# A change to a kernel

A Trainium2 kernel in raw Bass. Each change is traced through the code before it is run; then its result is given, and at the end why.

## The inputs

From the reference program:

~~~python
kernel_name = 'mk_prb_d1_jaxref_r4_a9d5df'
~~~

The reference program's inputs, by name, type and shape:

~~~text
L0_attn_x: float32 [8, 512, 256]
L0_attn_ln1_g: float32 [256]
L0_attn_ln1_b: float32 [256]
L0_attn_ln2_g: float32 [256]
L0_attn_ln2_b: float32 [256]
L0_attn_att_time_mix: float32 [1, 1, 256]
L0_attn_att_combined_mix: float32 [1, 1, 256]
L0_attn_time_decay: float32 [256]
L0_attn_time_first: float32 [256]
L0_attn_Wk: float32 [256, 256]
L0_attn_Wv: float32 [256, 256]
L0_attn_Wr: float32 [256, 256]
L0_attn_Wo: float32 [256, 256]
L0_attn_ffn_time_mix: float32 [1, 1, 256]
L0_attn_ffn_combined_mix: float32 [1, 1, 256]
L0_attn_Fk: float32 [1024, 256]
L0_attn_Fv: float32 [256, 1024]
L0_attn_Fr: float32 [256, 256]
L0_ffn_norm_weight: float32 [256]
L0_ffn_router_weight: float32 [16, 256]
L0_ffn_router_bias: float32 [16]
L0_ffn_fc1_weight: float32 [16, 1024, 256]
L0_ffn_fc1_bias: float32 [16, 1024]
L0_ffn_fc2_weight: float32 [16, 256, 1024]
L0_ffn_fc2_bias: float32 [16, 256]
~~~

## The kernel

This version passes the check below. Parts that the changes do not touch are left out, as marked.

~~~python
import numpy as np
import concourse.bass as bass
from concourse import mybir
from contextlib import ExitStack
F32, F32R, BF16, I32 = mybir.dt.float32, mybir.dt.float32r, mybir.dt.bfloat16, mybir.dt.int32
U32 = mybir.dt.uint32
ALU, ACT, AX = mybir.AluOpType, mybir.ActivationFunctionType, mybir.AxisListType
P = 128
NSEQ, T, C = 8, 512, 256
N = NSEQ * T
CC = C // P
TT = T // P
NT = N // P
H = 4 * C
HF = H // P
E, F, CAP = 16, 1024, N // 16
FF = F // P
HALVES = CAP // P
SEG = P // E
ROW = C + E
# ... lines 21 to 24 left out
DVE_PASS = 39
(LN1_G, LN1_B, LN2_G, LN2_B, TM1, CM1, TM2, CM2, DECAY, FIRST, NORM_W) = range(11)
# ... lines 27 to 32 left out
def build(nc, x, params, w_proj, w_fk, w_fv, router_w, router_b, fc1, fc1_b, fc2, fc2_b, const, bits_i, bits_f, out):
    rows = nc.dram_tensor("token_rows", (N, ROW), F32).ap()
# ... lines 35 to 37 left out
    with ctx:
        def sb(name, shape, dt=F32):
            return ctx.enter_context(nc.sbuf_tensor(name, shape, dt))
        def sem(name):
            return ctx.enter_context(nc.semaphore(name))
        prm = sb("prm", [P, 11, CC])
# ... lines 44 to 47 left out
        shift1 = sb("shift1", [P, CC])
        shift2 = sb("shift2", [P, CC])
# ... lines 50 to 61 left out
        idx = sb("idx", [P, 2 * E], U32)
        stat = sb("stat", [P, 10, NT])
        st = sb("st", [P, NT, 6])
        st2 = sb("st2", [P, TT, 6])
# ... lines 66 to 87 stand in the diff
            at[0] += n
            assert at[0] <= ARENA, at[0]
            return arena[:, at[0] - n:at[0]]
# ... lines 91 to 97 stand in the diff
        xres, obuf = (take(TT * C).rearrange("p (j c) -> p j c", j=TT) for _ in range(2))
        z2 = x4T.rearrange("p c t -> p (c t)").rearrange("p (j c) -> p j c", j=TT)
        at[0] = 0
        xall = take(NT * C)
# ... lines 102 to 108 stand in the diff
        lt, ex, pt, pm, mt = (take(NT * E) for _ in range(5))
        ph_i, pl_i = (take(NT * E).bitcast(I32) for _ in range(2))
        ph, pl = (take(NT * E // 2).bitcast(BF16) for _ in range(2))
# ... lines 112 to 118 stand in the diff
        idf = take(32).rearrange("p (g k) -> p g k", g=2)
        idr = take(P)[0:2 * E]
        at[0] = 0
        w1 = [zT[:, 0:2048].rearrange("p (c f) -> p c f", c=CC), zT[:, 4096:6144].rearrange("p (c f) -> p c f", c=CC)]
# ... lines 123 to 141 stand in the diff
        z_ready, zT_psum, zT_ready = sem("z_ready"), sem("zT_psum"), sem("zT_ready")
        lg_psum, lg_ready = sem("lg_psum"), sem("lg_ready")
        z_stored = [sem("z_stored0"), sem("z_stored1")]
        lg_stored = [sem("lg_stored0"), sem("lg_stored1")]
        xsel_in = sem("xsel_in")
        x1_ready, u1_ready, xm1_ready, u1_used = sem("x1_ready"), sem("u1_ready"), sem("xm1_ready"), sem("u1_used")
        k_done, r_done, v_done = sem("k_done"), sem("r_done"), sem("v_done")
        ek_ready, th_ready, v_used, th_used = sem("ek_ready"), sem("th_ready"), sem("v_used"), sem("th_used")
# ... lines 150 to 157 stand in the diff
        xres_in, out_stored = sem("xres_in"), sem("out_stored")
        cnt_ready, total_done = sem("cnt_ready"), sem("total_done")
        tok_psum, exp_ready, gates_ready, gates_stored = (sem(n) for n in (
            "tok_psum", "exp_ready", "gates_ready", "gates_stored"))
        sub_ready = sem("sub_ready")
        tail_cnt, tail_psum, onehots_ready, ids_psum = (sem(n) for n in (
            "tail_cnt", "tail_psum", "onehots_ready", "ids_psum"))
# ... lines 165 to 174 stand in the diff
            nc.tensor.matmul(o, wh, xl, start=False, stop=False)
            return nc.tensor.matmul(o, wl, xh, start=False, stop=stop)
        class Chain:
            def __init__(self, eng, s, per_round=()):
                self.eng, self.s, self.base, self.n = eng, s, 0, 0
                self.per_round = list(per_round)
            def step(self, ins):
                self.n += 1
                return ins.then_inc(self.s, 1)
            def join(self, behind=0):
                self.eng.wait_ge(self.s, self.base + (self.n - behind))
            def link(self, ins):
                self.step(ins)
                self.join()
                return ins
            def begin(self):
                self.start, self.base, self.n = self.base + self.n, 0, 0
                self.per, self.i = self.per_round.pop(0), 0
            def round(self, i):
                assert self.i == 0 or self.n == self.per, (self.n, self.per)
                self.base, self.n, self.i = self.start + i * self.per, 0, 1
            def end(self, rounds):
                assert self.n == self.per, (self.n, self.per)
                self.base, self.n = self.start + rounds * self.per, 0
        def after(eng, signal, value):
            if not (isinstance(value, int) and value <= 0):
                eng.wait_ge(signal, value)
        def tell(eng, ins, signal, value):
            ins.then_inc(signal, 1)
            eng.wait_ge(signal, value)
# ... lines 205 to 212 left out
        def pairs(eng, chain, n, body):
            chain.begin()
            for k in range(2):
                chain.round(k)
                body(k, k, True)
            with eng.Fori(1, n // 2) as j:
                for k in range(2):
# ... lines 220 to 225 stand in the diff
            x_t = x.rearrange("(g t p) c -> g p t c", g=4, p=P)
            sp.dma_start(cst[:, :], const).then_inc(const_in, 16)
            sp.dma_start(prm[:, :, :], params).then_inc(const_in, 16)
            for g in range(4):
                sp.dma_start(xall[:, g * 2048:(g + 1) * 2048].rearrange("p (t c) -> p t c", c=C), x_t[g]).then_inc(x_in[g], 16)
            sp.dma_start(rw[:, :, :], router_w).then_inc(router_in, 16)
            sp.dma_start(rb[:, :], router_b).then_inc(router_in, 16)
            sp.dma_start(bit_i[:, :], bits_i).then_inc(router_in, 16)
# ... lines 234 to 240 stand in the diff
                    sp.wait_ge(z_ready, 2 * j + k + 1)
                    sp.dma_start(z_rows[bass.ds(2 * j + k, 1), :, :, 0:C].rearrange("b p j r -> (b p) j r"), zst[k]).then_inc(z_stored[k], 16)
                    sp.wait_ge(lg_ready, 2 * j + k + 1)
                    sp.dma_start(logit_rows[bass.ds(2 * j + k, 1), :, :].rearrange("b e t -> (b e) t"), lgs[k]).then_inc(lg_stored[k], 16)
            for k in range(2):
                sp.wait_ge(lg_stored[k], 16 * NSEQ // 2)
                sp.wait_ge(z_stored[k], 16 * NSEQ // 2)
# ... lines 248 to 252 left out
            with sp.Fori(0, NSEQ - 1) as b:
                sp.wait_ge(out_ready, b + 1)
                sp.dma_start(out_b[bass.ds(b, 1), :, :, :].rearrange("b p j c -> (b p) j c"), obuf).then_inc(out_stored, 16)
                sp.wait_ge(out_stored, 16 * (b + 1))
                sp.dma_start(xres, x_b[bass.ds(b + 1, 1), :, :, :].rearrange("b p j c -> (b p) j c")).then_inc(xres_in, 16)
# ... lines 258 to 266 stand in the diff
            for q in range(TT):
                sp.dma_start(gate_rows[:, q, :, C:ROW],
                             gates[:, q * SEG * E:(q + 1) * SEG * E].rearrange("p (s e) -> p s e", e=E)).then_inc(gates_stored, 16)
            sp.wait_ge(ids_ready, 1)
            ids_v = index_rows.rearrange("(g e) (h l) -> (e h) g l", g=2, l=16)
            for g in range(2):
                sp.dma_start(ids_v[:, g, :], idf[:, g, :]).then_inc(ids_stored, 16)
# ... lines 274 to 331 stand in the diff
            ch.link(A.activation(decay[:, :], decay[:, :], ACT.Exp, scale=-1.0))
            A.activation(first[:, :], prm[:, FIRST, :], ACT.Exp).then_inc(mixing_ready, 1)
            act.wait_ge(router_in, 64)
            def stage_a(b, k, early):
                pair = (K_, V_)[k]
                act.wait_ge(zT_psum, b + 1)
                A.activation(zT_c[:, :, bass.ds(b * T, T)], pair[:, :, :], ACT.Copy).then_inc(zT_ready, 1)
# ... lines 339 to 341 left out
                A.activation(lgs[k], R_[0:E, k, :], ACT.Identity, bias=rb[:, 0:1]).then_inc(lg_ready, 1)
            pairs(act, ch, NSEQ, stage_a)
            def mix_in(b, k):
                for c in range(CC):
                    ch.step(A.activation(x1p[k][:, c, 1:T + 1], zT_c[:, c, bass.ds(b * T, T)], ACT.Identity,
# ... lines 347 to 353 stand in the diff
                A.activation(ek, ek, ACT.Exp).then_inc(ek_ready, 1)
                act.wait_ge(r_done, b + 1)
                after(act, y_ready, b)
                A.activation(th, R_[:, :, :], ACT.Tanh, scale=0.5).then_inc(th_ready, 1)
            def ffn(b):
                act.wait_ge(fr_done, b + 1)
                A.activation(thf, R_[:, :, :], ACT.Tanh, scale=0.5).then_inc(thf_ready, 1)
# ... lines 361 to 372 stand in the diff
                for j in range(TT):
                    last = A.activation(z2[:, j, :], K_[:, j // 2, (j % 2) * C:(j % 2 + 1) * C], ACT.Identity,
                                        scale=sm[:, 5, j:j + 1], bias=sm[:, 6, j:j + 1])
                last.then_inc(z2_ready, 1)
                act.wait_ge(z2T_done, b + 1)
                after(act, x4_ready, b)
                for c in range(CC):
                    last = A.activation(x3p[:, c, 1:T + 1], V_[:, c, :], ACT.Identity,
                                        scale=prm[:, LN2_G, c:c + 1], bias=prm[:, LN2_B, c:c + 1])
                last.then_inc(x3_ready, 1)
# ... lines 383 to 389 stand in the diff
            attention(0)
            mix_in(1, 1)
            norm2(0)
            def one(b, k):
                attention(b)
                last_one = isinstance(b, int)
                if not last_one:
                    act.wait_ge(x2_ready, b)
                    act.wait_ge(xm1_ready, b + 1)
                    mix_in(b + 1, 1 - k)
                ffn(b - 1)
                norm2(b)
            passes(act, ch, one)
# ... lines 403 to 427 stand in the diff
            M = nc.tensor
            pe.wait_ge(const_in, 32)
            def stage_a(b, k, early):
                pair = (K_, V_)[k]
                pe.wait_ge(z_ready, b + 1)
                if not early:
                    pe.wait_ge(zT_ready, b - 1)
                for j in range(TT):
                    for c in range(CC):
                        last = M.transpose(pair[:, c, j * P:(j + 1) * P], zst[k][:, j, c * P:(c + 1) * P], ident)
                last.then_inc(zT_psum, 1)
# ... lines 439 to 443 left out
                for c in range(CC):
                    last = M.matmul(R_[0:E, k, :], rwn[:, c, :], zT_c[:, c, bass.ds(b * T, T)], start=(c == 0), stop=(c == CC - 1))
                last.then_inc(lg_psum, 1)
# ... lines 447 to 451 left out
            def project(w, out_pair, sig):
                for m in range(CC):
                    for c in range(CC):
                        o = slice(m * P, (m + 1) * P)
                        last = product3(out_pair[:, m, :], wproj_h[:, w, c, o], wproj_l[:, w, c, o],
                                        *(v[:, c, :] for v in ((y_h, y_l) if w == 3 else (xm2_h, xm2_l) if w == 4 else (xm1_h, xm1_l))),
                                        start=(c == 0), stop=(c == CC - 1))
                last.then_inc(sig, 1)
            def kvr(b):
                pe.wait_ge(xm1_ready, b + 1)
                after(pe, z2_ready, b)
                project(0, K_, k_done)
                project(2, R_, r_done)
# ... lines 465 to 474 stand in the diff
                    pe.wait_ge(th_ready, b + 2)
                project(4, R_, fr_done)
                for f in range(HF):
                    if f >= 2:
                        pe.wait_ge(relu_done, b * HF + f - 1)
                    elif search and f == 0:
                        pe.wait_ge(ek_ready, b + 2)
                    for c in range(CC):
                        o = slice(f * P, (f + 1) * P)
                        last = product3(K_[:, f % 2, :], wfk_h[:, c, o], wfk_l[:, c, o], xm2_h[:, c, :], xm2_l[:, c, :],
                                        start=(c == 0), stop=(c == CC - 1))
                    last.then_inc(fk_done, 1)
                    if search and f % 2 == 0:
                        step_total(b, f // 2)
                    if f >= 2:
                        hidden_out(b, f - 2)
# ... lines 491 to 497 stand in the diff
                    total().then_inc(total_done, 1)
            def attention_out(b):
                pe.wait_ge(y_ready, b + 1)
                project(3, V_, wo_done)
            def to_tokens(pair, src, sig):
                for j in range(TT):
                    for c in range(CC):
                        last = M.transpose(pair[:, j // 2, (j % 2) * C + c * P:(j % 2) * C + (c + 1) * P],
                                           src[:, c, j * P:(j + 1) * P], ident)
                last.then_inc(sig, 1)
            def x4_tokens(b):
                pe.wait_ge(x4_ready, b + 1)
                pe.wait_ge(thf_ready, b + 1)
                to_tokens(R_, x4T, x4tok)
            def norm2(b):
# ... lines 513 to 516 left out
                for c in range(CC):
                    for j in range(TT):
                        last = M.transpose(V_[:, c, j * P:(j + 1) * P], z2[:, j, c * P:(c + 1) * P], ident)
                last.then_inc(z2T_done, 1)
# ... lines 521 to 533 left out
            for q in range(TT):
                last = M.transpose(K_[:, 0, q * P:(q + 1) * P], xsel[:, q * P:(q + 1) * P], ident)
            last.then_inc(tok_psum, 1)
            pe.wait_ge(tail_cnt, 1)
            M.matmul(V_[:, 0, 0:2], cst[:, BLOCK:BLOCK + P], cnt[:, 0:2], start=True, stop=True)
            M.matmul(V_[:, 0, 4:6], cst[:, TRI:TRI + P], cnt[:, 0:2], start=True, stop=True).then_inc(tail_psum, 1)
            pe.wait_ge(tail_cnt, 2)
            M.matmul(V_[:, 0, 0:1], cst[:, TRI:TRI + P], cnt[:, 0:1], start=True, stop=True).then_inc(tail_psum, 1)
            pe.wait_ge(tail_cnt, 3)
            for q in range(TT):
                last = M.transpose(V_[:, 1, q * P:(q + 1) * P], pos[:, q * P:(q + 1) * P], ident)
            last.then_inc(tail_psum, 1)
            pe.wait_ge(onehots_ready, 1)
            for n in range(NT):
                for g in range(2):
                    lo, hi = (n * E + g * 8) * 16, (n * E + g * 8 + 8) * 16
                    last = M.matmul(O_[:, g, 0:256], onehot[:, lo:hi], place[:, 2 * lo:2 * hi], start=(n == 0), stop=(n == NT - 1))
# ... lines 551 to 592 stand in the diff
                dve.wait_ge(x_in[g], 16)
                for t in range(8 * g, 8 * g + 8):
                    ins = V.bn_stats(st[:, t, :], xall[:, t * C:(t + 1) * C])
            ch.link(ins)
            def moments(s, mean, dif, m2, var, tmp):
                ch.step(V.tensor_tensor(mean, s[:, :, 1], s[:, :, 4], ALU.add))
# ... lines 599 to 604 left out
            V.tensor_scalar(stat[:, 3, :], stat[:, 7, :], EPS, None, ALU.add).then_inc(var_ready, 1)
# ... lines 606 to 608 left out
            V.tensor_scalar(stat[:, 5, :], stat[:, 8, :], EPS, None, ALU.add).then_inc(var2_ready, 1)
# ... lines 610 to 614 left out
            for c in range(CC):
                ins = V.tensor_scalar(rwn[:, c, :], rw[:, c, :], prm[:, NORM_W, c:c + 1], None, ALU.mult)
            ins.then_inc(rwn_ready, 1)
# ... lines 618 to 620 left out
            def stage_a(b, k, early):
# ... lines 622 to 624 left out
                for j in range(TT):
                    t = b * TT + j
                    ins = V.tensor_scalar(zst[k][:, j, :], xall[:, bass.ds(t * C, C)], stat[:, 8, bass.ds(t, 1)],
                                          stat[:, 9, bass.ds(t, 1)], ALU.mult, ALU.add)
                ins.then_inc(z_ready, 1)
            pairs(dve, ch, NSEQ, stage_a)
            dve.wait_ge(proj_in, 16)
            ch.link(V.tensor_scalar(raw_proj[:, 3, :, :], raw_proj[:, 3, :, :], 0.5, None, ALU.mult))
            ch.link(V.tensor_copy(wproj_h[:, :, :, :], raw_proj))
            ch.step(V.tensor_tensor(wproj_l[:, :, :, :], raw_proj, wproj_h[:, :, :, :].bitcast(F32), ALU.subtract))
            dve.wait_ge(fk_in, 16)
# ... lines 636 to 642 stand in the diff
                dve.wait_ge(lg_stored[k], 8 * NSEQ)
            for v in (*x1p, x3p):
# ... lines 645 to 647 left out
            tell(dve, V.memset(bp[:, :, 0:1], 0.0), arena_b, 1)
            dve.wait_ge(xsel_in, 16)
            V.tensor_scalar(junk[:, :], xsel[:, :], 0.0, None, ALU.is_ge, ALU.add, accum_out=cnt[:, 0:1]).then_inc(cnt_ready, 1)
# ... lines 651 to 665 left out
            def mix(b, src, u, shift, cm, hi, lo, ready):
                ch.step(V.scalar_tensor_tensor(xm[:, 0, :], src[:, 0, 0:T], shift[:, 0:1], u[:, 0, :], ALU.mult, ALU.add))
                ch.link(V.scalar_tensor_tensor(xm[:, 1, :], src[:, 1, 0:T], shift[:, 1:2], u[:, 1, :], ALU.mult, ALU.add))
                ch.link(V.scalar_tensor_tensor(xm[:, 1, :], src[:, 1, 2:T + 2], prm[:, cm, 1:2], xm[:, 1, :], ALU.mult, ALU.add))
                ch.link(V.tensor_copy(hi[:, :, :], xm))
                tell(dve, V.tensor_tensor(lo[:, :, :], xm, hi[:, :, :].bitcast(F32), ALU.subtract), ready, b + 1)
            def wkv(b, search):
                dve.wait_ge(k_done, b + 1)
                V.tensor_scalar(ek, K_[:, :, :], K_CLAMP, None, ALU.min).then_inc(clamp_ready, 1)
# ... lines 675 to 704 left out
                after(dve, wo_done, b)
                ch.link(V.tensor_copy(y_h[:, :, :], kv))
                if search:
                    decide(b, 4)
# ... lines 709 to 717 stand in the diff
            def ffn_out(b):
                dve.wait_ge(x4tok, b + 1)
                dve.wait_ge(xres_in, 16 * b + 16)
                tell(dve, V.tensor_tensor(obuf.rearrange("p (a j) c -> p a (j c)", a=2), R_[:, :, :],
                                        xres.rearrange("p (a j) c -> p a (j c)", a=2), ALU.add), out_ready, b + 1)
# ... lines 723 to 725 left out
            def norm2(b):
                dve.wait_ge(x2tok, b + 1)
                after(dve, z2_ready, b)
                for j in range(TT):
                    ins = V.bn_stats(st2[:, j, :], K_[:, j // 2, (j % 2) * C:(j % 2 + 1) * C])
                ch.link(ins)
                moments(st2, sm[:, 0, :], sm[:, 1, :], sm[:, 2, :], sm[:, 3, :], sm[:, 7, :])
                V.tensor_scalar(sm[:, 4, :], sm[:, 3, :], EPS, None, ALU.add).then_inc(v2_ready, 1)
                dve.wait_ge(r2_ready, b + 1)
# ... lines 735 to 741 stand in the diff
            mix1(1, 1)
            residual1(0, 0)
# ... lines 744 to 761 left out
            dve.wait_ge(out_stored, 16 * NSEQ)
# ... lines 763 to 809 left out
            tell(dve, V.tensor_scalar(place_v[:, :, 0, :], place_v[:, :, 0, :], cst[:, PCOL:PCOL + 1], None, ALU.mult), onehots_ready, 1)
            dve.wait_ge(ids_psum, 1)
            for g in range(2):
                ch.link(V.tensor_tensor(diag, O_[:, g, 0:256].rearrange("p (e k) -> p e k", e=8),
                                        cst[:, DIAG:DIAG + 8].unsqueeze(2).to_broadcast([P, 8, 32]), ALU.mult))
                ch.link(V.tensor_reduce(ids[:, g, :], diag.rearrange("p e k -> p k e"), AX.X, ALU.add))
# ... lines 816 to 832 stand in the diff
    A = {k: np.asarray(v) for k, v in inputs.items()}
    a = {k[len("L0_attn_"):]: v for k, v in A.items() if k.startswith("L0_attn_")}
    m = {k[len("L0_ffn_"):]: v for k, v in A.items() if k.startswith("L0_ffn_")}
# ... lines 836 to 879 left out
~~~

## The check

Each version is built for the chip and then run in the instruction-level simulator with its race detector on. The run must end, and the outputs must be finite and agree with the reference within bounds. A version can fail by a data race, a semaphore race, a deadlock, NaN or inf, wrong values, a read of memory that it has not written, or a refusal by the build. The simulator fills memory that was never written with NaN and refuses most reads of bytes that still belong to an earlier tile.

## Change 1, to the kernel above

~~~diff
--- before.py
+++ after.py
@@ -66,22 +66,27 @@
         sm = sb("sm", [P, 8, TT])
         negh = sb("negh", [P, NT])
         junk = sb("junk", [P, T], BF16)
-        hr = [sb(f"hr{i}", [P, T]) for i in range(2)]
-        wproj_h = sb("wproj_h", [P, 5, CC, C], F32R)
-        wproj_l = sb("wproj_l", [P, 5, CC, C], F32R)
-        wfk_h = sb("wfk_h", [P, CC, H], F32R)
-        wfk_l = sb("wfk_l", [P, CC, H], F32R)
-        xm1_h = sb("xm1_h", [P, CC, T], F32R)
-        xm1_l = sb("xm1_l", [P, CC, T], F32R)
-        xm2_h = sb("xm2_h", [P, CC, T], F32R)
-        xm2_l = sb("xm2_l", [P, CC, T], F32R)
-        y_h = sb("y_h", [P, CC, T], F32R)
-        y_l = sb("y_l", [P, CC, T], F32R)
-        wfv = sb("wfv", [P, HF, C])
+        hr, h32 = ([sb(f"{n}{i}", [P, T]) for i in range(2)] for n in ("hr", "h"))
+        ROUNDED = 22528
+        rounded = sb("rounded", [P, ROUNDED], F32R)
+        taken = [0]
+        def round_take(n):
+            taken[0] += n
+            assert taken[0] <= ROUNDED, taken[0]
+            return rounded[:, taken[0] - n:taken[0]]
+        wproj_h, wproj_l = (round_take(5 * CC * C).rearrange("p (w c o) -> p w c o", w=5, c=CC) for _ in range(2))
+        wfk_h, wfk_l = (round_take(CC * H).rearrange("p (c o) -> p c o", c=CC) for _ in range(2))
+        wfv_h, wfv_l = (round_take(HF * C).rearrange("p (f o) -> p f o", f=HF) for _ in range(2))
+        xm1_h, xm1_l, xm2_h, xm2_l, y_h, y_l = (round_take(CC * T).rearrange("p (c t) -> p c t", c=CC) for _ in range(6))
+        h_h, h_l = ([round_take(T) for _ in range(3)] for _ in range(2))
+        taken[0] = 0
+        w1_h, w1_l = ([round_take(CC * F).rearrange("p (c f) -> p c f", c=CC) for _ in range(2)] for _ in range(2))
+        w2_h, w2_l = ([round_take(FF * C).rearrange("p (f d) -> p f d", f=FF) for _ in range(2)] for _ in range(2))
+        xe_h, xe_l = ([round_take(CC * CAP).rearrange("p (c n) -> p c n", c=CC) for _ in range(2)] for _ in range(2))
+        he_h, he_l = ([round_take(2 * CAP).rearrange("p (i n) -> p i n", i=2) for _ in range(FF // 2)] for _ in range(2))
         zT = sb("zT", [P, CC * N])
         zT_c = zT[:, :].rearrange("p (c n) -> p c n", c=CC)
-        hid = sb("hid", [P, HF, T])
-        ARENA = 19340
+        ARENA = 17200
         arena = sb("arena", [P, ARENA])
         at = [0]
         def take(n):
@@ -91,7 +96,8 @@
         x1p = [take(CC * (T + 2)).rearrange("p (c t) -> p c t", c=CC) for _ in range(2)]
         def chunks():
             return take(CC * T).rearrange("p (c t) -> p c t", c=CC)
-        u1, u2, xm, ek, th, kv, num, den, x2T, thf, x4T = (chunks() for _ in range(11))
+        u, xm, ek, th, kv, num, den, thf, x4T = (chunks() for _ in range(9))
+        x2T = kv
         ap = take(CC * (T + 1)).rearrange("p (c t) -> p c t", c=CC)
         bp = take(CC * (T + 1)).rearrange("p (c t) -> p c t", c=CC)
         x3p = take(CC * (T + 2)).rearrange("p (c t) -> p c t", c=CC)
@@ -102,7 +108,8 @@
         zst = [take(TT * C).rearrange("p (j c) -> p j c", j=TT) for _ in range(2)]
         raw_proj = take(5 * CC * C).rearrange("p (w c o) -> p w c o", w=5, c=CC)
         raw_fk = take(CC * H).rearrange("p (c o) -> p c o", c=CC)
-        lgs = [take(T)[0:E] for _ in range(2)]
+        raw_fv = take(HF * C).rearrange("p (f o) -> p f o", f=HF)
+        lgs = [hr[k][0:E, :] for k in range(2)]
         at[0] = 0
         gt, eq, eqpre, mask, pre, pos = (take(T) for _ in range(6))
         ones = take(T)
@@ -112,7 +119,7 @@
         smx = take(4 * NT).rearrange("p (k n) -> p k n", k=4)
         iota_b = take(8).bitcast(BF16)
         tile_b = take(NT // 2).bitcast(BF16)
-        onehot = hid[:, :, :].rearrange("p f t -> p (f t)").bitcast(BF16)
+        onehot = zT[:, 4096:8192].bitcast(BF16)
         place = take(NT * E * 16).bitcast(BF16)
         diag = take(2 * P).rearrange("p (e k) -> p e k", e=8)
         ids = take(2 * 32).rearrange("p (g k) -> p g k", g=2)
@@ -123,19 +130,21 @@
         w2 = [zT[:, 2048:4096].rearrange("p (f d) -> p f d", f=FF), zT[:, 6144:8192].rearrange("p (f d) -> p f d", f=FF)]
         xe = [take(HALVES * ROW).rearrange("p (h r) -> p h r", h=HALVES) for _ in range(2)]
         xeT = [take(CC * CAP).rearrange("p (c n) -> p c n", c=CC) for _ in range(2)]
-        he = [take(FF * CAP).rearrange("p (f n) -> p f n", f=FF) for _ in range(2)]
-        ye = [take(HALVES * C).rearrange("p (h d) -> p h d", h=HALVES) for _ in range(2)]
+        he = [take(2 * CAP).rearrange("p (i n) -> p i n", i=2) for _ in range(2)]
+        ye = take(HALVES * C).rearrange("p (h d) -> p h d", h=HALVES)
         yg = [take(HALVES * C).rearrange("p (h d) -> p h d", h=HALVES) for _ in range(2)]
         b2 = [take(C) for _ in range(2)]
         b1f = take(E * FF)
         b1 = b1f.rearrange("p (e f) -> p e f", e=E)
-        idx2 = sb("idx2", [P, 2, 2], U32)
+        gate = take(2 * HALVES).rearrange("p (k h) -> p k h", k=2)
+        idx_g = sb("idx_g", [P, 2, HALVES], U32)
+        idx_s = sb("idx_s", [P, 2, HALVES], U32)
         ps = [ctx.enter_context(nc.psum_tensor(f"pair{i}", [P, 2, T], F32)) for i in range(4)]
         K_, V_, R_, O_ = ps
         const_in, proj_in, fk_in, fv_in, router_in, b1_in = (sem(n) for n in (
             "const_in", "proj_in", "fk_in", "fv_in", "router_in", "b1_in"))
         x_in = [sem(f"x_in{g}") for g in range(4)]
-        dve_done, act_done, pool_done = sem("dve_done"), sem("act_done"), sem("pool_done")
+        dve_done, act_done = sem("dve_done"), sem("act_done")
         zero_done, var_ready, rstd_ready, var2_ready, rstd2_ready = (sem(n) for n in (
             "zero_done", "var_ready", "rstd_ready", "var2_ready", "rstd2_ready"))
         arena_b, mixing_ready = sem("arena_b"), sem("mixing_ready")
@@ -150,8 +159,9 @@
         y_ready, wo_done, x2_ready, x2tok = sem("y_ready"), sem("wo_done"), sem("x2_ready"), sem("x2tok")
         v2_ready, r2_ready, ln2_ready = sem("v2_ready"), sem("r2_ready"), sem("ln2_ready")
         z2_ready, z2T_done, u2_ready, xm2_ready = sem("z2_ready"), sem("z2T_done"), sem("u2_ready"), sem("xm2_ready")
-        fr_done, thf_ready, fk_done, relu_done, h_ready, fv_done = (sem(n) for n in (
-            "fr_done", "thf_ready", "fk_done", "relu_done", "h_ready", "fv_done"))
+        fr_done, thf_ready, fk_done, relu_done, hh_ready = (sem(n) for n in (
+            "fr_done", "thf_ready", "fk_done", "relu_done", "hh_ready"))
+        hl_ready, h_used = sem("hl_ready"), sem("h_used")
         clamp_ready = sem("clamp_ready")
         x3_ready, rwn_ready = sem("x3_ready"), sem("rwn_ready")
         x4_ready, x4tok, out_ready = sem("x4_ready"), sem("x4tok"), sem("out_ready")
@@ -165,10 +175,13 @@
         ids_ready, ids_stored, idr_in, idT_psum, idx_ready = (sem(n) for n in (
             "ids_ready", "ids_stored", "idr_in", "idT_psum", "idx_ready"))
         w1_in, w2_in, b2_in = ([sem(f"{n}_in{i}") for i in range(2)] for n in ("w1", "w2", "b2"))
-        idx2_early, idx2_ready = sem("idx2_early"), sem("idx2_ready")
+        idx_g_early, idx_g_ready, idx_s_early, idx_s_ready = (sem(n) for n in (
+            "idx_g_early", "idx_g_ready", "idx_s_early", "idx_s_ready"))
         rows_in = [sem("rows_in0"), sem("rows_in1")]
-        xeT_psum, xeT_ready, fc1_done, he_ready, fc2_done, ye_ready, yg_ready = (sem(n) for n in (
-            "xeT_psum", "xeT_ready", "fc1_done", "he_ready", "fc2_done", "ye_ready", "yg_ready"))
+        w1h_ready, w1l_ready, w2h_ready, w2l_ready = (sem(n) for n in ("w1h_ready", "w1l_ready", "w2h_ready", "w2l_ready"))
+        xeT_psum, xeT_ready, xeh_ready, xel_ready = (sem(n) for n in ("xeT_psum", "xeT_ready", "xeh_ready", "xel_ready"))
+        fc1_done, gelu_done, heh_ready, hel_ready, fc2_done, ye_ready, yg_ready = (sem(n) for n in (
+            "fc1_done", "gelu_done", "heh_ready", "hel_ready", "fc2_done", "ye_ready", "yg_ready"))
         added = sem("added")
         def product3(o, wh, wl, xh, xl, start, stop):
             nc.tensor.matmul(o, wh, xh, start=start, stop=False)
@@ -220,6 +233,16 @@
                     chain.round(2 * j + k)
                     body(2 * j + k, k, False)
             chain.end(n)
+        def first_of(i):
+            return isinstance(i, int) and i == 0
+        def last_of(i, n):
+            return isinstance(i, int) and i == n - 1
+        def experts(eng, body):
+            body(0, 0)
+            with eng.Fori(0, (E - 2) // 2) as j:
+                for k in range(2):
+                    body(1 + 2 * j + k, (1 + k) % 2)
+            body(E - 1, (E - 1) % 2)
         block = ctx.enter_context(nc.Block())
         @block.sync
         def _(sp):
@@ -234,7 +257,7 @@
             sp.dma_start(bit_f[:, :], bits_f).then_inc(router_in, 16)
             sp.dma_start(raw_proj, w_proj).then_inc(proj_in, 16)
             sp.dma_start(raw_fk, w_fk).then_inc(fk_in, 16)
-            sp.dma_start(wfv[:, :, :], w_fv).then_inc(fv_in, 16)
+            sp.dma_start(raw_fv, w_fv).then_inc(fv_in, 16)
             z_rows = rows.rearrange("(b j p) r -> b p j r", b=NSEQ, p=P)
             with sp.Fori(0, NSEQ // 2) as j:
                 for k in range(2):
@@ -258,9 +281,8 @@
             sp.wait_ge(out_ready, NSEQ)
             sp.dma_start(out_b[NSEQ - 1], obuf).then_inc(out_stored, 16)
             sp.wait_ge(u1_ready, NSEQ)
-            for k in range(2):
-                sp.dma_start(w1[k], fc1[k]).then_inc(w1_in[k], 16)
-                sp.dma_start(w2[k], fc2[k]).then_inc(w2_in[k], 16)
+            sp.dma_start(w1[0], fc1[0]).then_inc(w1_in[0], 16)
+            sp.dma_start(w2[0], fc2[0]).then_inc(w2_in[0], 16)
             sp.wait_ge(out_stored, 16 * NSEQ)
             sp.wait_ge(gates_ready, 1)
             gate_rows = rows.rearrange("(s q p) r -> p q s r", s=SEG, p=P)
@@ -274,58 +296,78 @@
             sp.wait_ge(ids_stored, 32)
             sp.dma_start(idr, index_rows.rearrange("e (h n) -> (e h) n", n=P)).then_inc(idr_in, 16)
             sp.wait_ge(idx_ready, 1)
+            sp.dma_start(w1[1], fc1[1]).then_inc(w1_in[1], 16)
             sp.dma_start(b1, fc1_b).then_inc(b1_in, 16)
+            sp.dma_start(w2[1], fc2[1]).then_inc(w2_in[1], 16)
             for k in range(2):
                 sp.dma_start(b2[k], fc2_b[k:k + 1, :].to_broadcast([P, C])).then_inc(b2_in[k], 16)
             with sp.Fori(1, E // 2) as j:
                 for k in range(2):
                     e = 2 * j + k
-                    sp.wait_ge(fc2_done, e - 1)
+                    sp.wait_ge(w1l_ready, e - 1)
                     sp.dma_start(w1[k], fc1[bass.ds(e, 1), :, :, :].rearrange("e p c f -> (e p) c f")).then_inc(w1_in[k], 16)
+                    sp.wait_ge(w2l_ready, e - 1)
                     sp.dma_start(w2[k], fc2[bass.ds(e, 1), :, :, :].rearrange("e p f d -> (e p) f d")).then_inc(w2_in[k], 16)
                     sp.wait_ge(ye_ready, e - 1)
                     sp.dma_start(b2[k], fc2_b[bass.ds(e, 1), :].to_broadcast([P, C])).then_inc(b2_in[k], 16)
         @block.gpsimd
         def _(pool):
-            ch = Chain(pool, pool_done, [0])
             G = nc.gpsimd
             pool.wait_ge(zero_done, 1)
             pool.wait_ge(var_ready, 1)
             G.tensor_tensor(stat[:, 4, :], stat[:, 3, :], negh[:, :], ALU.pow).then_inc(rstd_ready, 1)
             pool.wait_ge(var2_ready, 1)
             G.tensor_tensor(stat[:, 6, :], stat[:, 5, :], negh[:, :], ALU.pow).then_inc(rstd2_ready, 1)
-            with pool.Fori(0, NSEQ) as b:
+            def rstd2(b):
                 pool.wait_ge(v2_ready, b + 1)
                 G.tensor_tensor(sm[:, 5, :], sm[:, 4, :], negh[:, 0:TT], ALU.pow).then_inc(r2_ready, 1)
-            for q in range(1):
-                pool.wait_ge(gates_stored, 16 * TT)
+            def hidden_low(b):
+                for f in range(HF):
+                    pool.wait_ge(hh_ready, b * HF + f + 1)
+                    G.tensor_tensor(h_l[f % 3], h32[f % 2][:, :], h_h[f % 3].bitcast(F32), ALU.subtract).then_inc(hl_ready, 1)
+            rstd2(0)
+            with pool.Fori(1, NSEQ) as b:
+                hidden_low(b - 1)
+                rstd2(b)
+            hidden_low(NSEQ - 1)
+            pool.wait_ge(gates_stored, 16 * TT)
+            pool.wait_ge(idx_ready, 1)
+            pool.wait_ge(out_stored, 16 * NSEQ)
+            def gather(e, k):
+                early = isinstance(e, int) and e < 2
+                after(pool, xel_ready, 0 if early else e - 1)
+                G.tensor_copy(idx_g[:, k, :], idx[:, bass.ds(2 * e, 2)]).then_inc(idx_g_early if early else idx_g_ready, 1)
                 pool.wait_ge(idx_ready, 1)
-                pool.wait_ge(out_stored, 16 * NSEQ)
+                pool.wait_ge(*((idx_g_early, e + 1) if early else (idx_g_ready, e - 1)))
+                for h in range(HALVES):
+                    G.indirect_dma_start(out=xe[k][:, h, :], out_offset=None, in_=rows,
+                                         in_offset=bass.IndirectOffsetOnAxis(ap=idx_g[:, k, h:h + 1], axis=0)).then_inc(rows_in[k], 16)
             def scatter(e, k):
-                pool.wait_ge(idx_ready, 1)
                 pool.wait_ge(yg_ready, e + 1)
                 after(pool, added, 2 * 16 * e)
+                G.tensor_copy(idx_s[:, k, :], idx[:, bass.ds(2 * e, 2)]).then_inc(idx_s_ready, 1)
+                pool.wait_ge(idx_ready, 1)
+                pool.wait_ge(idx_s_ready, e + 1)
                 for h in range(HALVES):
-                    G.indirect_dma_start(out=out, out_offset=bass.IndirectOffsetOnAxis(ap=idx2[:, k, h:h + 1], axis=0),
+                    G.indirect_dma_start(out=out, out_offset=bass.IndirectOffsetOnAxis(ap=idx_s[:, k, h:h + 1], axis=0),
                                          in_=yg[k][:, h, :], in_offset=None, compute_op=ALU.add).then_inc(added, 16)
-            def slot(e, k, early):
-                if not early:
-                    pool.wait_ge(yg_ready, e - 1)
-                    pool.wait_ge(added, 2 * 16 * (e - 1))
-                G.tensor_copy(idx2[:, k, :], idx[:, bass.ds(2 * e, 2)]).then_inc(idx2_early if early else idx2_ready, 1)
-                pool.wait_ge(idx_ready, 1)
-                pool.wait_ge(*((idx2_early, e + 1) if early else (idx2_ready, e - 1)))
-                for h in range(HALVES):
-                    G.indirect_dma_start(out=xe[k][:, h, :], out_offset=None, in_=rows,
-                                         in_offset=bass.IndirectOffsetOnAxis(ap=idx2[:, k, h:h + 1], axis=0)).then_inc(rows_in[k], 16)
-                if not (early and k == 0):
+            def w1_low(e, k):
+                pool.wait_ge(w1h_ready, e + 1)
+                G.tensor_tensor(w1_l[k], w1[k], w1_h[k].bitcast(F32), ALU.subtract).then_inc(w1l_ready, 1)
+            def slot(e, k):
+                if not last_of(e, E):
+                    gather(e + 1, 1 - k)
+                    w1_low(e + 1, 1 - k)
+                if not first_of(e):
                     scatter(e - 1, 1 - k)
-            pairs(pool, ch, E, slot)
+            gather(0, 0)
+            w1_low(0, 0)
+            experts(pool, slot)
             scatter(E - 1, 1)
             pool.wait_ge(added, 2 * 16 * E)
         @block.scalar
         def _(act):
-            ch = Chain(act, act_done, [0, 2, 0])
+            ch = Chain(act, act_done, [0, 2])
             A = nc.scalar
             act.wait_ge(const_in, 32)
             ch.link(A.activation(decay[:, :], prm[:, DECAY, :], ACT.Exp))
@@ -347,7 +389,7 @@
                                          scale=prm[:, LN1_G, c:c + 1], bias=prm[:, LN1_B, c:c + 1]))
                 ch.join()
                 for c in range(CC):
-                    last = A.activation(u1[:, c, :], x1p[k][:, c, 1:T + 1], ACT.Copy, scale=prm[:, TM1, c:c + 1])
+                    last = A.activation(u[:, c, :], x1p[k][:, c, 1:T + 1], ACT.Copy, scale=prm[:, TM1, c:c + 1])
                 last.then_inc(u1_ready, 1)
             def attention(b):
                 act.wait_ge(clamp_ready, b + 1)
@@ -361,12 +403,18 @@
                 for f in range(HF + 1):
                     if f < HF:
                         if f >= 2:
-                            act.wait_ge(h_ready, b * HF + f - 1)
+                            act.wait_ge(hh_ready, b * HF + f - 1)
                         act.wait_ge(fk_done, b * HF + f + 1)
                         A.activation(hr[f % 2][:, :], K_[:, f % 2, :], ACT.Relu).then_inc(relu_done, 1)
                     if f > 0:
                         act.wait_ge(relu_done, b * HF + f)
-                        A.activation(hid[:, f - 1, :], hr[(f - 1) % 2][:, :], ACT.Square).then_inc(h_ready, 1)
+                        g = f - 1
+                        if g >= 2:
+                            act.wait_ge(hl_ready, b * HF + g - 1)
+                        if g >= 3:
+                            act.wait_ge(h_used, b * HF + g - 2)
+                        A.activation(h32[g % 2][:, :], hr[g % 2][:, :], ACT.Square)
+                        A.activation(h_h[g % 3], hr[g % 2][:, :], ACT.Square).then_inc(hh_ready, 1)
             def norm2(b):
                 act.wait_ge(ln2_ready, b + 1)
                 after(act, z2T_done, b)
@@ -383,7 +431,7 @@
                 act.wait_ge(x3_ready, b + 1)
                 after(act, xm2_ready, b)
                 for c in range(CC):
-                    last = A.activation(u2[:, c, :], x3p[:, c, 1:T + 1], ACT.Copy, scale=prm[:, TM2, c:c + 1])
+                    last = A.activation(u[:, c, :], x3p[:, c, 1:T + 1], ACT.Copy, scale=prm[:, TM2, c:c + 1])
                 last.then_inc(u2_ready, 1)
             act.wait_ge(arena_b, 1)
             mix_in(0, 0)
@@ -403,25 +451,47 @@
             ffn(NSEQ - 1)
             act.wait_ge(sub_ready, 1)
             A.activation(ex, lt, ACT.Exp).then_inc(exp_ready, 1)
-            act.wait_ge(b1_in, 16)
-            def slot(e, k, early):
+            def w_high(e, k, w, w_h, w_in, used, ready):
+                act.wait_ge(w_in[k], 8 * (e - k) + 16)
+                after(act, used, 4 * (e - 1))
+                A.activation(w_h[k], w[k], ACT.Copy).then_inc(ready, 1)
+            def w1_high(e, k):
+                w_high(e, k, w1, w1_h, w1_in, fc1_done, w1h_ready)
+            def w2_high(e, k):
+                w_high(e, k, w2, w2_h, w2_in, fc2_done, w2h_ready)
+            def rows_to_channels(e, k):
                 act.wait_ge(xeT_psum, e + 1)
-                if not early:
-                    act.wait_ge(fc1_done, 4 * (e - 1))
+                after(act, xel_ready, e - 1)
                 for c in range(CC):
                     last = A.activation(xeT[k][:, c, :], K_[:, k, c * CAP:(c + 1) * CAP], ACT.Copy,
                                         scale=prm[:, NORM_W, c:c + 1])
                 last.then_inc(xeT_ready, 1)
-                if not early:
-                    act.wait_ge(fc2_done, e - 1)
-                for fp in range(FF // 2):
-                    act.wait_ge(fc1_done, 4 * e + fp + 1)
-                    bank = (V_, R_)[fp // 2]
-                    for i in range(2):
-                        last = A.activation(he[k][:, 2 * fp + i, :], bank[:, fp % 2, i * CAP:(i + 1) * CAP], ACT.Gelu,
-                                            bias=b1f[:, bass.ds(e * FF + 2 * fp + i, 1)])
-                    last.then_inc(he_ready, 1)
-            pairs(act, ch, E, slot)
+            def gelu(e, fp):
+                act.wait_ge(fc1_done, 4 * e + fp + 1)
+                if not (first_of(e) and fp < 2):
+                    act.wait_ge(hel_ready, 4 * e + fp - 1)
+                for i in range(2):
+                    last = A.activation(he[fp % 2][:, i, :], V_[:, fp % 2, i * CAP:(i + 1) * CAP], ACT.Gelu,
+                                        bias=b1f[:, bass.ds(e * FF + 2 * fp + i, 1)])
+                last.then_inc(gelu_done, 1)
+            def slot(e, k):
+                more = not last_of(e, E)
+                gelu(e, 0)
+                if more:
+                    w1_high(e + 1, 1 - k)
+                gelu(e, 1)
+                if more:
+                    rows_to_channels(e + 1, 1 - k)
+                gelu(e, 2)
+                if more:
+                    w2_high(e + 1, 1 - k)
+                gelu(e, 3)
+            act.wait_ge(idx_ready, 1)
+            w1_high(0, 0)
+            w2_high(0, 0)
+            rows_to_channels(0, 0)
+            act.wait_ge(b1_in, 16)
+            experts(act, slot)
         @block.tensor
         def _(pe):
             ch = Chain(pe, act_done, [0, 0, 0])
@@ -465,10 +535,12 @@
                 after(pe, u2_ready, b)
                 project(1, V_, v_done)
             def hidden_out(b, f):
-                pe.wait_ge(h_ready, b * HF + f + 1)
+                pe.wait_ge(hl_ready, b * HF + f + 1)
                 for m in range(CC):
-                    last = M.matmul(O_[:, m, :], wfv[:, f, m * P:(m + 1) * P], hid[:, f, :], start=(f == 0), stop=(f == HF - 1))
-                return last
+                    o = slice(m * P, (m + 1) * P)
+                    last = product3(O_[:, m, :], wfv_h[:, f, o], wfv_l[:, f, o], h_h[f % 3], h_l[f % 3],
+                                    start=(f == 0), stop=(f == HF - 1))
+                last.then_inc(h_used, 1)
             def ffn(b, search):
                 pe.wait_ge(xm2_ready, b + 1)
                 if search:
@@ -491,7 +563,7 @@
                 if search:
                     step_total(b, 4)
                 hidden_out(b, HF - 2)
-                hidden_out(b, HF - 1).then_inc(fv_done, 1)
+                hidden_out(b, HF - 1)
             def step_total(b, i):
                 if i < STEPS:
                     pe.wait_ge(cnt_ready, b * STEPS + i + 2)
@@ -551,42 +623,58 @@
             last.then_inc(ids_psum, 1)
             pe.wait_ge(idr_in, 16)
             M.transpose(K_[:, 1, 0:2 * E], idr, cst[0:2 * E, IDENT:IDENT + 2 * E]).then_inc(idT_psum, 1)
-            pe.wait_ge(idx_ready, 1)
-            def back(e, k):
-                pe.wait_ge(he_ready, 4 * (e + 1))
-                pe.wait_ge(w2_in[k], 8 * (e - k) + 16)
-                for h in range(HALVES):
-                    for f in range(FF):
-                        last = M.matmul(O_[:, k, h * C:(h + 1) * C], he[k][:, f, h * P:(h + 1) * P], w2[k][:, f, :],
-                                        start=(f == 0), stop=(f == FF - 1))
-                last.then_inc(fc2_done, 1)
-            def slot(e, k, early):
+            def rows_to_channels(e, k):
                 pe.wait_ge(rows_in[k], 16 * (e - k) + 32)
-                if not early:
-                    pe.wait_ge(xeT_ready, e - 1)
+                after(pe, xeT_ready, e - 1)
                 for c in range(CC):
                     for h in range(HALVES):
                         last = M.transpose(K_[:, k, c * CAP + h * P:c * CAP + (h + 1) * P], xe[k][:, h, c * P:(c + 1) * P], ident)
                 last.then_inc(xeT_psum, 1)
-                pe.wait_ge(xeT_ready, e + 1)
-                pe.wait_ge(w1_in[k], 8 * (e - k) + 16)
-                for fp in range(FF // 2):
-                    bank = (V_, R_)[fp // 2]
-                    if not (early and k == 0):
-                        pe.wait_ge(he_ready, 4 * (e - 1) + fp + 1)
-                    for i in range(2):
-                        f = 2 * fp + i
-                        for c in range(CC):
-                            last = M.matmul(bank[:, fp % 2, i * CAP:(i + 1) * CAP], w1[k][:, c, f * P:(f + 1) * P], xeT[k][:, c, :],
-                                            start=(c == 0), stop=(c == CC - 1))
-                    last.then_inc(fc1_done, 1)
-                if not (early and k == 0):
-                    back(e - 1, 1 - k)
-            pairs(pe, ch, E, slot)
-            back(E - 1, 1)
+            def fc1_pair(e, k, fp):
+                if fp == 0:
+                    pe.wait_ge(w1l_ready, e + 1)
+                    pe.wait_ge(xel_ready, e + 1)
+                if not (first_of(e) and fp < 2):
+                    pe.wait_ge(gelu_done, 4 * e + fp - 1)
+                for i in range(2):
+                    f = slice((2 * fp + i) * P, (2 * fp + i + 1) * P)
+                    for c in range(CC):
+                        last = product3(V_[:, fp % 2, i * CAP:(i + 1) * CAP], w1_h[k][:, c, f], w1_l[k][:, c, f],
+                                        xe_h[k][:, c, :], xe_l[k][:, c, :], start=(c == 0), stop=(c == CC - 1))
+                last.then_inc(fc1_done, 1)
+            def fc2_pair(e, k, fp):
+                if fp == 0:
+                    pe.wait_ge(w2l_ready, e + 1)
+                    after(pe, ye_ready, e - 1)
+                pe.wait_ge(hel_ready, 4 * e + fp + 1)
+                for i in range(2):
+                    for h in range(HALVES):
+                        t = slice(h * P, (h + 1) * P)
+                        last = product3((R_, O_)[k][:, h, 0:C], he_h[fp][:, i, t], he_l[fp][:, i, t],
+                                        w2_h[k][:, 2 * fp + i, :], w2_l[k][:, 2 * fp + i, :],
+                                        start=(fp == 0 and i == 0), stop=(fp == 3 and i == 1))
+                last.then_inc(fc2_done, 1)
+            def slot(e, k):
+                fc1_pair(e, k, 0)
+                if not first_of(e):
+                    fc2_pair(e - 1, 1 - k, 2)
+                fc1_pair(e, k, 1)
+                if not first_of(e):
+                    fc2_pair(e - 1, 1 - k, 3)
+                if not last_of(e, E):
+                    rows_to_channels(e + 1, 1 - k)
+                fc1_pair(e, k, 2)
+                fc2_pair(e, k, 0)
+                fc1_pair(e, k, 3)
+                fc2_pair(e, k, 1)
+            pe.wait_ge(idx_ready, 1)
+            rows_to_channels(0, 0)
+            experts(pe, slot)
+            fc2_pair(E - 1, 1, 2)
+            fc2_pair(E - 1, 1, 3)
         @block.vector
         def _(dve):
-            ch = Chain(dve, dve_done, [0, DVE_PASS, 0])
+            ch = Chain(dve, dve_done, [0, DVE_PASS])
             V = nc.vector
             V.memset(negh[:, :], -0.5).then_inc(zero_done, 1)
             for g in range(4):
@@ -636,7 +724,9 @@
             ch.link(V.tensor_copy(wfk_h[:, :, :], raw_fk))
             ch.step(V.tensor_tensor(wfk_l[:, :, :], raw_fk, wfk_h[:, :, :].bitcast(F32), ALU.subtract))
             dve.wait_ge(fv_in, 16)
-            ch.link(V.tensor_scalar(wfv[:, :, :], wfv[:, :, :], 0.5, None, ALU.mult))
+            ch.link(V.tensor_scalar(raw_fv, raw_fv, 0.5, None, ALU.mult))
+            ch.link(V.tensor_copy(wfv_h[:, :, :], raw_fv))
+            ch.step(V.tensor_tensor(wfv_l[:, :, :], raw_fv, wfv_h[:, :, :].bitcast(F32), ALU.subtract))
             dve.wait_ge(zT_psum, NSEQ)
             for k in range(2):
                 dve.wait_ge(z_stored[k], 8 * NSEQ)
@@ -709,9 +799,9 @@
                 tell(dve, V.tensor_tensor(y_l[:, :, :], kv, y_h[:, :, :].bitcast(F32), ALU.subtract), y_ready, b + 1)
             def mix1(b, k):
                 dve.wait_ge(u1_ready, b + 1)
-                mix(b, x1p[k], u1, shift1, CM1, xm1_h, xm1_l, xm1_ready)
+                mix(b, x1p[k], u, shift1, CM1, xm1_h, xm1_l, xm1_ready)
             def ffn_end(b):
-                dve.wait_ge(fv_done, b + 1)
+                dve.wait_ge(h_used, HF * (b + 1))
                 dve.wait_ge(thf_ready, b + 1)
                 ch.link(V.scalar_tensor_tensor(x4T, thf, 1.0, O_[:, :, :], ALU.add, ALU.mult))
                 tell(dve, V.tensor_tensor(x4T, x4T, x3p[:, :, 1:T + 1], ALU.add), x4_ready, b + 1)
@@ -735,7 +825,7 @@
                 tell(dve, V.scalar_tensor_tensor(sm[:, 6, :], sm[:, 0, :], -1.0, sm[:, 5, :], ALU.mult, ALU.mult), ln2_ready, b + 1)
             def mix2(b):
                 dve.wait_ge(u2_ready, b + 1)
-                mix(b, x3p, u2, shift2, CM2, xm2_h, xm2_l, xm2_ready)
+                mix(b, x3p, u, shift2, CM2, xm2_h, xm2_l, xm2_ready)
             dve.wait_ge(mixing_ready, 1)
             mix1(0, 0)
             wkv(0, False)
@@ -816,17 +906,46 @@
             tell(dve, V.scalar_tensor_tensor(idf, ids[:, :, 16:32], float(P), ids[:, :, 0:16], ALU.mult, ALU.add), ids_ready, 1)
             dve.wait_ge(idT_psum, 1)
             V.tensor_copy(idx[:, :], K_[:, 1, 0:2 * E]).then_inc(idx_ready, 1)
-            def slot(e, k, early):
-                dve.wait_ge(fc2_done, e + 1)
+            def split_rows(e, k):
+                V.tensor_copy(gate[:, k, :], xe[k][:, :, bass.ds(e + C, 1)].rearrange("p h o -> p (h o)"))
+                dve.wait_ge(xeT_ready, e + 1)
+                after(dve, fc1_done, 4 * (e - 1))
+                tell(dve, V.tensor_copy(xe_h[k], xeT[k]), xeh_ready, e + 1)
+                V.tensor_tensor(xe_l[k], xeT[k], xe_h[k].bitcast(F32), ALU.subtract).then_inc(xel_ready, 1)
+            def split_hidden(e, fp):
+                dve.wait_ge(gelu_done, 4 * e + fp + 1)
+                if not first_of(e):
+                    dve.wait_ge(fc2_done, 4 * e + fp - 3)
+                tell(dve, V.tensor_copy(he_h[fp], he[fp % 2]), heh_ready, 4 * e + fp + 1)
+                V.tensor_tensor(he_l[fp], he[fp % 2], he_h[fp].bitcast(F32), ALU.subtract).then_inc(hel_ready, 1)
+            def w2_low(e, k):
+                dve.wait_ge(w2h_ready, e + 1)
+                V.tensor_tensor(w2_l[k], w2[k], w2_h[k].bitcast(F32), ALU.subtract).then_inc(w2l_ready, 1)
+            def result(e, k):
+                dve.wait_ge(fc2_done, 4 * e + 4)
                 dve.wait_ge(b2_in[k], 8 * (e - k) + 16)
-                if not early:
-                    dve.wait_ge(added, 2 * 16 * (e - 1))
-                tell(dve, V.tensor_tensor(ye[k], O_[:, k, :].rearrange("p (h d) -> p h d", h=HALVES),
-                                        b2[k].unsqueeze(1).to_broadcast([P, HALVES, C]), ALU.add), ye_ready, e + 1)
+                after(dve, added, 2 * 16 * (e - 1))
+                tell(dve, V.tensor_tensor(ye, (R_, O_)[k][:, :, 0:C], b2[k].unsqueeze(1).to_broadcast([P, HALVES, C]), ALU.add),
+                     ye_ready, e + 1)
                 for h in range(HALVES):
-                    ins = V.tensor_scalar(yg[k][:, h, :], ye[k][:, h, :], xe[k][:, h, bass.ds(e + C, 1)], None, ALU.mult)
-                ins.then_inc(yg_ready, 1)
-            pairs(dve, ch, E, slot)
+                    ins = V.tensor_scalar(yg[k][:, h, :], ye[:, h, :], gate[:, k, h:h + 1], None, ALU.mult)
+                tell(dve, ins, yg_ready, e + 1)
+            def slot(e, k):
+                more = not last_of(e, E)
+                split_hidden(e, 0)
+                split_hidden(e, 1)
+                if not first_of(e):
+                    result(e - 1, 1 - k)
+                if more:
+                    split_rows(e + 1, 1 - k)
+                split_hidden(e, 2)
+                if more:
+                    w2_low(e + 1, 1 - k)
+                split_hidden(e, 3)
+            split_rows(0, 0)
+            w2_low(0, 0)
+            experts(dve, slot)
+            result(E - 1, 1)
 def kernel(**inputs):
     import concourse.bacc as bacc
     from concourse.bass_utils import run_bass_kernel_spmd
~~~

### Trace

1. Hunks, in diff order.
- SBUF: `h32` is added; one F32R buffer `rounded` (22528 per partition) holds two successive layouts; `hid` is gone; ARENA falls from 19340 to 17200.
- Attention arena: `u1`/`u2` become `u`, and `x2T` becomes `kv`.
- Load arena: `raw_fv` is added and `lgs` moves into `hr`.
- Router arena: `onehot` moves to `zT[:, 4096:8192]`.
- Expert arena: `he` shrinks, `ye` becomes single, `gate` is new; `idx2` splits into `idx_g`/`idx_s`.
- Semaphores: hidden high/low and expert high/low signals replace the old ones.
- Helpers `first_of`, `last_of`, `experts`.
- Sync: `raw_fv` load, later `w1[1]`/`w2[1]` loads, new reuse waits.
- Pool: `hidden_low`, `gather`, `scatter`, `w1_low`.
- Scalar: two Squares per chunk, weight copies, new expert slot.
- Tensor: three-product `hidden_out`, `fc1_pair`, `fc2_pair`.
- Vector: `wfv` split, `h_used` wait, `split_rows`, `split_hidden`, `w2_low`, `result`.

2. Space. `rounded` first layout: 5120 + 4096 + 4096 + 6144 + 3072 = 22528. Second: 8192 + 8192 + 2048 + 4096 = 22528. Both meet the assert exactly. Arena: load 8192 + 2048 + 2560 + 2048 + 2048 = 16896; attention 2056 + 9216 + 2052 + 1028 + 2048 = 16400; router ends at 16504; experts at 5316. All are below 17200. The changed large tensors total 90112 + 32768 + 68800 + 8192 = 199872 bytes, against 69632 + 32768 + 16384 + 77360 + 4096 = 200240 before. Space shrinks, so there is no overflow from this change.

3. `raw_fv` lies at 14848..16896 and `xres` now at 14352..15376. Could the first `xres` load overwrite `raw_fk`/`raw_fv` while the vector engine still splits them? Later `xres` loads follow `out_ready`. The first load is in the left-out lines 248 to 252, so whether it waits on `arena_b` cannot be seen. This stays open and carries no weight.

4. Shared `u`. In `norm2(0)` the scalar engine writes u2 after u1(1) was written for `mix1(1, 1)`. The scalar engine first waits `ln2_ready`, produced by the vector engine's `norm2(0)`. That needs `x2tok`, which follows from `residual1(0, 0)`, issued after `mix1(1, 1)`, whose `tell` waits for its own completion. That direction closes. In the other direction, `mix_in(b + 1, ...)` must follow `mix2(b - 1)`; the vector pass body is left out, so the place of `mix2` cannot be read.

5. `x2T = kv`. `y_l` reads `kv` under a `tell` before `wo_done` can rise, so `residual1` comes later. The tensor engine reads x2T before raising `x2tok`, and the vector `norm2` waits `x2tok` at b + 1. No conflict appears in the printed lines. `lgs` in `hr`: the vector engine waits `lg_stored` before `arena_b`, and the scalar engine waits `arena_b` before any Relu into `hr`. This closes.

6. Hidden ring. At g=2 the scalar engine waits `hl_ready` 8b+1 before rewriting `h32[0]`; at g=3 it waits `h_used` 8b+1 before rewriting `h_h[0]`; at g=7 it waits `h_used` 8b+5, given by `hidden_out(b, 4)` in the tensor trip f=6, which needs only `relu_done` up to 8b+5. No cycle. Across sequences, `fr_done` comes from the tensor engine after all of the previous `hidden_out`, and matmuls complete in program order (the Trainium skill, TensorE page). Pool runs `hidden_low(b - 1)` before `rstd2(b)`, matching the scalar order `ffn(b - 1)` then `norm2(b)`. This closes without deadlock.

7. Expert weights. `onehot` in the second half of `zT` is read before `ids_psum`; `w1[1]` and `w2[1]` are loaded after `idx_ready`. For e=2 the sync engine waits `w1l_ready` 1 and `w2l_ready` 1, by which time both the copy and the subtraction of expert 0 are done. `w1_h[0]` for e=2 waits `fc1_done` 4, which is all of expert 0. Closed by `after(act, used, 4 * (e - 1))`.

8. Expert rows. Who fills `xe`, and does each reader wait? Pool's `gather(0, 0)` starts two indirect DMAs with `.then_inc(rows_in[k], 16)`, and the tensor engine waits `pe.wait_ge(rows_in[k], 16 * (e - k) + 32)`, which is 32 for e=0. The vector engine runs
`V.tensor_copy(gate[:, k, :], xe[k][:, :, bass.ds(e + C, 1)]...)`
as the first line of `split_rows`, and only then `dve.wait_ge(xeT_ready, e + 1)`. Does something earlier on the vector queue cover the gather? For e=0 the preceding instruction is `V.tensor_copy(idx[:, :], ...).then_inc(idx_ready, 1)`. Pool waits that very `idx_ready` before it copies the index and issues the gather. So the read follows with no wait at all, while the write starts from the signal just sent.

9. Do the later trips recover? In slot 0 the vector engine waits `gelu_done` 1 and 2 (with the waits of its own `tell` calls) before `split_rows(1, 1)`. `gelu_done` 2 needs fc1 of expert 0, hence `rows_in[0]`, but not `rows_in[1]`. The tensor engine waits for expert 1's rows only after `fc1_pair(0, 0, 1)`, and the scalar engine runs `rows_to_channels(1, 1)` after `gelu(0, 1)`. In a middle trip e=6, `split_rows(7, 1)` follows `result(5, 1)`, which waits `fc2_done` 24, `b2_in` and `added`; none of these covers the gather of expert 7. The read of `xe[k]` is unordered with the gather's write in every trip. The old slot read `xe[k]` after `fc2_done`, which did imply `rows_in`.

10. What would that read hold? `xe[0]` covers arena 0..544 and the gates are at 256 and 528, formerly `gt` and `eq`. Those bytes were written earlier, so NaN is not the natural first symptom. The DMA page of the Trainium skill says data has landed only once the full increment has arrived, and this reader awaits none of it.

11. Remaining places. `he_h[fp]` waits `fc2_done` 4e+fp-3 before reuse; `he[fp % 2]` waits `hel_ready` 4e+fp-1; V_ waits `gelu_done`; R_/O_ wait `ye_ready`. In `fc2_pair` the two h halves accumulate in separate banks. Slot 0 unwinds without a cycle: `gelu(0, 2)` needs `hel_ready` 1, and `w2_low(1, 1)` needs a copy issued after `gelu(0, 2)`. Pool's compute operands are all SBUF.

12. Weighing. The certain fault is the gate copy ahead of the `xeT_ready` wait, met first at e=0 and present on every schedule, since no chain of waits leads from the gather to that read. Stale gates would also give wrong values, but the unordered pair comes first. The open points of steps 3 and 4 would, if real, also be races. The forecast is a reported data race on `xe`.

Verdict before the run: it fails with a data race (chance of passing: 4 in 100).

### Result

The version failed with a data race.

~~~text
RaceCondition: Single-core race (core 0)
WRITE(arena) without proper synchronization with prior op READ(arena) which is DVE instruction #581, but this WRITE is only synchronized with DVE instructions through #580. The current op is SDMA packets on SWDGE queue 0 (qPoolDynamic) engines 0,1,2,3,4,5,6,7,8,9,10,11,12,13,14,15 (#0 on engine 0).
Prior Instruction I-3740 : DVE TensorCopy out=[dt.float32@arena_set+5312:[[17200, 128], [1, 2]]] in=[dt.float32@arena_set+256:[[17200, 128], [272, 2]]] 
Current Instruction I-275 :  PL DMACopy out=[dt.float32@arena_set:[[17200, 128], [1, 272]]] in=[dt.float32@token_rows_set:[[272, 4096], [1, 272]], dt.uint32@idx_g_set:[[4, 128], [1, 1]], R[Pool_last_index_273]] queue=qPoolDynamic mode=Copy oob_is_err=True cce_op=AluOpType.bypass single_packet=False ant_dge_precooked=False  update:S[rows_in0]+=16
~~~

## Trying a fix

Step 8 found this fault. DVE #581, I-3740, is the gate copy of split_rows(0, 0): it reads arena +256 with step 272 and writes gate at +5312. The gather I-275 into xe[0] is ordered only through #580. The copy must follow xeT_ready, which descends from rows_in.

~~~diff
--- before.py
+++ after.py
@@ -908,6 +908,6 @@
             V.tensor_copy(idx[:, :], K_[:, 1, 0:2 * E]).then_inc(idx_ready, 1)
             def split_rows(e, k):
+                dve.wait_ge(xeT_ready, e + 1)
                 V.tensor_copy(gate[:, k, :], xe[k][:, :, bass.ds(e + C, 1)].rearrange("p h o -> p (h o)"))
-                dve.wait_ge(xeT_ready, e + 1)
                 after(dve, fc1_done, 4 * (e - 1))
                 tell(dve, V.tensor_copy(xe_h[k], xeT[k]), xeh_ready, e + 1)
~~~

rows_in leads through xeT_psum to xeT_ready, so each gate copy now follows its gather. The later xel_ready signal still covers that read before xe[k] is refilled, and the xeh_ready wait still precedes the use of gate. No wait, count or byte is added, and the moved wait newly holds back only the gate copy, which signals nothing, so no new cycle appears. The risk is a fault later in the expert loop that the early stop hid; the printed ring counts, buffer reuse and PSUM groups there agree when recounted. Chance of passing: 88 in 100.

The patched version stopped with an error in the simulator.

~~~text
ValueError: sem-ge-reg wait on semaphore #209 (added) compares with register DVE_tmp_3811 = -32, which the hardware reads as unsigned 4294967264. A wait value must be between 0 and 2147483647.
~~~

### A second try, on top of the first

The reported race is gone; another fault now shows. With a loop value, slot(e, k) calls result(e - 1, 1 - k). At e = 1 its argument is 0, and after(dve, added, 2 * 16 * (e - 1)) yields -32. The helper skips only Python ints, so change 1's new experts loop, which starts at register value 1, emits that wait. The other printed expert waits stay at 0 or above: fc2_done starts at 4 - 3, gelu_done at 4 - 1, and ye_ready in fc2_pair and added in scatter at 0. Before result(e) rewrites yg[k], added must still have reached 32 * (e - 1), and the repair must keep that order. Placing that wait at the end of slot(e) makes the register value 0 to 416, while slot 0 skips it and the last slot waits 448. Clamping or dropping the wait would need more code or expose yg.

~~~diff
--- before.py
+++ after.py
@@ -925,5 +925,4 @@
                 dve.wait_ge(fc2_done, 4 * e + 4)
                 dve.wait_ge(b2_in[k], 8 * (e - k) + 16)
-                after(dve, added, 2 * 16 * (e - 1))
                 tell(dve, V.tensor_tensor(ye, (R_, O_)[k][:, :, 0:C], b2[k].unsqueeze(1).to_broadcast([P, HALVES, C]), ALU.add),
                      ye_ready, e + 1)
@@ -943,4 +942,5 @@
                     w2_low(e + 1, 1 - k)
                 split_hidden(e, 3)
+                after(dve, added, 2 * 16 * (e - 1))
             split_rows(0, 0)
             w2_low(0, 0)
~~~

Each result(e) still comes after the same count of added, since slot(e) ends with that wait and result(e) runs in slot(e + 1) or after the last one. The wait needs scatter(e - 2), issued by Pool in its slot(e - 1), which needs nothing later from the vector engine, so no cycle forms. Space is unchanged. The remaining risk is a fault deeper in the loop than either run reached. Chance of passing: 87 in 100.

The patched version passed the check.

The check passes: the race and the negative wait value are both gone; the patched version was not run on a chip. The moved wait keeps the count that protects `yg`. The first forecast's "the printed ring counts, buffer reuse and PSUM groups there agree" was false: the wait on `added` had the value -32 in the first loop trip.

## Why change 1 failed

The rule for the race comes from the code and the first message: a read of `xe[k]` must wait on something that follows the gather's full `rows_in[k]` count. The earlier kernel's vector engine read `xe[k]` only after `fc2_done`, which implied `rows_in`. A chip would be harmed: engines run independently, so the copy can take stale bytes as the gate, and `yg` is scaled by them.

The rule for the second fault comes from the second message and `after`: a wait value held in a register must not be negative, because the message says that the hardware reads it as unsigned, and a test on Python ints cannot skip it. The earlier kernel unrolled slots 0 and 1 as `early` and left the wait on `added` out of them. Its loop began at slot 2, where that value was 32. The new loop begins at slot 1 and passes the expert before it.

The trace in hindsight. Step 8 decided the first stop: the gate copy precedes its wait, and only `idx_ready` links it to the gather. Step 9 showed that later trips are not covered either.

Step 9 also named the `added` wait in `result`, but for a middle trip. No step evaluated it at the first loop trip, slot 1, and step 11 left that wait out of its list; this was the second fault.

Step 6 is false in "which needs only `relu_done` up to 8b+5": `hidden_out(b, 4)` in that trip also waits `hl_ready` 8b+5, and under `search` `step_total(b, 3)` is called before it. Chunk 4 is squared before chunk 7, so the `hl_ready` wait adds no cycle.

Steps 3 and 4 rested on left-out lines and were left open; the patched version shows no race there in the simulator. Step 10's stale gate values were not seen as an outcome; the race stopped the run first.

To carry over. When a read of a gathered buffer is moved to an earlier place on its queue, check that the wait which implies the gather's full semaphore count stands before that read, not after it. When a loop is peeled less than before, evaluate each wait value at its first register trip; none may be negative.
